# A change to a kernel

A Trainium2 kernel in Tile for eight cores. Each change is traced through the code before it is run; then its result is given, and at the end why.

## The inputs

From the reference program:

~~~python
kernel_name = 'mk_conv_seq_d1_conv_nchw512_372756'
_drawn_inputs = setup_float32
def setup_float32(seed: int = 0):
    np.random.seed(seed)
    _w = jnp.asarray
    def _rec_inputs():
        import jax
        import jax.numpy as jnp
        _gk = jax.random.key(0)
        x = 7.22e-05 + 1 * jax.random.normal(jax.random.fold_in(_gk, 1), (16, 512, 32, 32), jnp.float32)
        return x
    x = _rec_inputs()
    def _L0_conv_setup():
        import jax, jax.numpy as jnp
        import numpy as np
        NUM_GROUPS = 32
        EPS = 1e-06
        NUM_HEADS = 8
        def group_norm32(x, gamma, beta):
            b, c, h, w = x.shape
            xf = x.astype(jnp.float32).reshape(b, NUM_GROUPS, -1)
            mean = xf.mean(axis=-1, keepdims=True)
            var = xf.var(axis=-1, keepdims=True)
            xn = ((xf - mean) * jax.lax.rsqrt(var + EPS)).reshape(b, c, h, w)
            xn = xn * gamma[None, :, None, None] + beta[None, :, None, None]
            return xn.astype(x.dtype)
        key = jax.random.key(0)
        ks = jax.random.split(key, 4)
        b, c, h, w = (16, 512, 32, 32)
        x = jax.random.normal(ks[0], (b, c, h, w), dtype=jnp.float32)
        w_qkv = jax.random.normal(ks[1], (3 * c, c), dtype=jnp.float32) * (1.0 / np.sqrt(c))
        b_qkv = jnp.zeros((3 * c,), dtype=jnp.float32)
        w_proj = jax.random.normal(ks[2], (c, c), dtype=jnp.float32) * (1.0 / np.sqrt(c))
        b_proj = jnp.zeros((c,), dtype=jnp.float32)
        gamma = jnp.ones((c,), dtype=jnp.float32)
        beta = jnp.zeros((c,), dtype=jnp.float32)
        return {'x': x, 'w_qkv': w_qkv, 'b_qkv': b_qkv, 'w_proj': w_proj, 'b_proj': b_proj, 'gamma': gamma, 'beta': beta}
    _L0_conv_all = _L0_conv_setup()
    _L0_conv_in = {k: v for k, v in _L0_conv_all.items() if k in ('w_qkv', 'b_qkv', 'w_proj', 'b_proj', 'gamma', 'beta', )}
    del _L0_conv_all
    return {
        "x": x,
        "L0_conv_w_qkv": _L0_conv_in["w_qkv"],
        "L0_conv_b_qkv": _L0_conv_in["b_qkv"],
        "L0_conv_w_proj": _L0_conv_in["w_proj"],
        "L0_conv_b_proj": _L0_conv_in["b_proj"],
        "L0_conv_gamma": _L0_conv_in["gamma"],
        "L0_conv_beta": _L0_conv_in["beta"],
    }
def setup_float32(seed=0):
    import zlib
    import numpy as np
    out = dict(_drawn_inputs(seed))
    spreads = {'L0_conv_b_qkv': (0.0, 0.1),
     'L0_conv_b_proj': (0.0, 0.1),
     'L0_conv_gamma': (1.0, 0.2),
     'L0_conv_beta': (0.0, 0.1)}
    factors = {}
    for name, (base, spread) in spreads.items():
        noise = np.random.default_rng([zlib.crc32(name.encode()), seed]).standard_normal(out[name].shape)
        drawn = base * np.exp(spread * noise) if base else spread * noise
        out[name] = jnp.asarray(drawn.astype(out[name].dtype))
    for name, factor in factors.items():
        out[name] = (out[name] * factor).astype(out[name].dtype)
    return out
def setup_inputs():
    return {k: jnp.asarray(v).astype(jnp.bfloat16) for k, v in setup_float32(0).items()}
~~~

## The kernel

This version passes the check below.

~~~python
import concourse.bass as bass
import concourse.tile as tile
from concourse import mybir
from concourse.masks import make_identity
from concourse.libnrt import PhysicalAddress
from concourse.kernels.custom_comms.operand import get_peer_info
BF = mybir.dt.bfloat16
F32 = mybir.dt.float32
ACT = mybir.ActivationFunctionType
OP = mybir.AluOpType
ET = mybir.EngineType
L2P = {PhysicalAddress.from_phys(p).to_logical(): PhysicalAddress.from_phys(p) for p in range(128)}
NB = 2
NT = 4
HW = 1024
SCALE = 0.125
EPS = 1e-6
SLICES = {0: [(0, 512), (512, 512)], 1: [(0, 512), (512, 256), (768, 256)]}
def input_shard_spec():
    return {"x": (("core_a", "core_b", "hbm"), None, None, None)}
class Step:
    __slots__ = ("b", "si", "n0", "ns", "pair", "ms", "unit")
class Unit:
    __slots__ = ("b", "si", "n0", "ns", "pair", "steps", "idx", "ptiles")
def build_units():
    units = []
    for b in range(NB):
        combos = []
        for si, (n0, ns) in enumerate(SLICES[b]):
            for pair in range(4):
                combos.append((si, n0, ns, pair))
        for si, n0, ns, pair in combos:
            u = Unit()
            u.b, u.si, u.n0, u.ns, u.pair, u.idx = b, si, n0, ns, pair, len(units)
            u.steps = []
            u.ptiles = {}
            units.append(u)
    steps = []
    for u in units:
        per = 512 // u.ns
        for m0 in range(0, 8, per):
            s = Step()
            s.b, s.si, s.n0, s.ns, s.pair, s.unit = u.b, u.si, u.n0, u.ns, u.pair, u
            s.ms = list(range(m0, m0 + per))
            u.steps.append(len(steps))
            steps.append(s)
    return units, steps
def kernel(tc, ins, outs):
    nc = tc.nc
    out = outs[0]
    x, wqkv, bqkv = ins["x"], ins["L0_conv_w_qkv"], ins["L0_conv_b_qkv"]
    wproj, bproj = ins["L0_conv_w_proj"], ins["L0_conv_b_proj"]
    gamma, beta = ins["L0_conv_gamma"], ins["L0_conv_beta"]
    units, steps = build_units()
    pieces = [(b, si, n0, ns) for b in range(NB) for si, (n0, ns) in enumerate(SLICES[b])]
    land = {}
    for b, si, n0, ns in pieces:
        land[b, si] = nc.dram_tensor(f"land_{b}_{si}", [8, 128, NT * ns], BF)
    from contextlib import ExitStack
    with ExitStack() as st:
        def pool(name, bufs=1, **kw):
            return st.enter_context(tc.tile_pool(name=name, bufs=bufs, **kw))
        const = pool("const")
        psS = pool("psS", 2, space=bass.MemoryType.PSUM)
        psM = pool("psM", 4, space=bass.MemoryType.PSUM)
        ppool = pool("ppool", 34)
        work = pool("work", 2)
        opool = pool("opool", 3)
        xs = [const.tile([128, NT, HW], BF, name=f"x{b}") for b in range(NB)]
        xn = [const.tile([128, NT, HW], BF, name=f"xn{b}") for b in range(NB)]
        wT = const.tile([128, NT, 1536], BF, name="wT")
        wpT = const.tile([128, NT, 512], BF, name="wpT")
        qk = [[const.tile([128, 2, HW], BF, name=f"qk{b}_{p}") for p in range(4)] for b in range(NB)]
        vv = [[const.tile([128, 8, 65], BF, name=f"v{b}_{m}") for m in range(8)] for b in range(NB)]
        ident = const.tile([128, 128], BF, name="ident")
        gmat = const.tile([128, 128], F32, name="gmat")
        par = const.tile([24, 128], BF, name="par")
        parT = const.tile([128, 24], F32, name="parT")
        bvb = const.tile([128, 512], BF, name="bvb")
        rzall = const.tile([128, 128], F32, name="rzall")
        def xsrc(b, t):
            return x[b, t * 128:(t + 1) * 128].rearrange("p h w -> p (h w)")
        for t in range(NT):
            nc.sync.dma_start(out=xs[0][:, t], in_=xsrc(0, t))
        nc.gpsimd.dma_start(out=par[0:4], in_=gamma.rearrange("(t p) -> t p", p=128))
        nc.gpsimd.dma_start(out=par[4:8], in_=beta.rearrange("(t p) -> t p", p=128))
        nc.gpsimd.dma_start(out=par[8:12], in_=bproj.rearrange("(t p) -> t p", p=128))
        nc.gpsimd.dma_start(out=par[12:24], in_=bqkv.rearrange("(t p) -> t p", p=128))
        for k in range(NT):
            nc.sync.dma_start(out=wT[:, k, 0:1024], in_=wqkv[0:1024, k * 128:(k + 1) * 128], transpose=True)
        for k in range(NT):
            nc.sync.dma_start(out=wT[:, k, 1024:1536], in_=wqkv[1024:1536, k * 128:(k + 1) * 128], transpose=True)
        for k in range(NT):
            nc.sync.dma_start(out=wpT[:, k, :], in_=wproj[:, k * 128:(k + 1) * 128], transpose=True)
        nc.sync.dma_start(out=bvb[:], in_=bqkv[1024:1536].rearrange("(a n) -> a n", a=1).to_broadcast([128, 512]))
        nc.sync.dma_start(out=xs[1][:], in_=x[1].rearrange("(t p) h w -> p t (h w)", p=128))
        st.enter_context(tc.manual_schedule(engines={ET.PE, ET.DVE, ET.Activation, ET.Pool}))
        make_identity(nc, ident[:])
        nc.gpsimd.memset(gmat[:], 1.0 / 16)
        nc.gpsimd.affine_select(out=gmat[:].rearrange("p (g j) -> p g j", j=16), in_=gmat[:].rearrange("p (g j) -> p g j", j=16),
                                pattern=[[-16, 8], [0, 16]], compare_op=OP.is_ge, fill=0.0, base=0, channel_multiplier=1)
        nc.gpsimd.affine_select(out=gmat[:].rearrange("p (g j) -> p g j", j=16), in_=gmat[:].rearrange("p (g j) -> p g j", j=16),
                                pattern=[[16, 8], [0, 16]], compare_op=OP.is_ge, fill=0.0, base=15, channel_multiplier=-1)
        for b in range(NB):
            for m in range(8):
                nc.gpsimd.memset(vv[b][m][:, :, 64:65], 1.0)
        def mm_tile(shape, dtype, name):
            return psM.tile(shape, dtype, name=name, tag="mm")
        wm = const.tile([128, 512], BF, name="wm")
        nc.vector.memset(wm[:], 0.0)
        epst = const.tile([128, 1], F32, name="epst")
        nc.vector.memset(epst[:], EPS)
        sq = const.tile([128, 1], F32, name="sq")
        nc.scalar.activation(sq[:], epst[:], ACT.Sqrt)
        def warm(n):
            wps = mm_tile([128, 512], F32, "wps")
            for i in range(n):
                nc.tensor.matmul(wps[:], wm[:, 0:128], wm[:], start=True, stop=True)
        warm(24)
        ptp = mm_tile([128, 24], BF, "ptp")
        nc.tensor.transpose(ptp[:], par[:], ident[0:24, 0:24])
        gT, bT, bpT, bqT = parT[:, 0:4], parT[:, 4:8], parT[:, 8:12], parT[:, 12:24]
        st2s = [const.tile([128, NT + 1, 2], F32, name=f"st2_{b}") for b in range(NB)]
        abt = [const.tile([128, 2, NT], F32, name=f"ab{b}") for b in range(NB)]
        def stat_tiles(b, halves):
            bss = {}
            for t, hs in halves:
                bss[t] = work.tile([128, 2, 6], F32, name=f"bs{t}")
                for h in hs:
                    nc.vector.bn_stats(bss[t][:, h], xs[b][:, t, h * 512:(h + 1) * 512])
            for t, hs in halves:
                nc.vector.bn_aggr(st2s[b][:, t], bss[t][:, 0:len(hs)].rearrange("p a f -> p (a f)"))
            for t, hs in halves:
                mt = st2s[b][:, t, 0:1]
                nc.vector.scalar_tensor_tensor(st2s[b][:, t, 1:2], mt, mt, st2s[b][:, t, 1:2], op0=OP.mult, op1=OP.add)
                if len(hs) == 1:
                    nc.vector.tensor_scalar(st2s[b][:, t], st2s[b][:, t], 0.5, None, op0=OP.mult)
        def stat_act(b, t, col, lo):
            junk = work.tile([128, HW], BF, name="junk")
            src = xs[b][:, t, lo:HW]
            nc.scalar.activation(junk[:, lo:HW], src, ACT.Identity, scale=1.0 / HW, accum_out=st2s[b][:, col, 0:1])
            nc.scalar.activation(junk[:, lo:HW], src, ACT.Square, scale=1.0 / 32, accum_out=st2s[b][:, col, 1:2])
        def stat_fin(b):
            st2 = st2s[b]
            gp = mm_tile([128, NT, 2], F32, "gp")
            nc.tensor.matmul(gp[:].rearrange("p t k -> p (t k)"), gmat[:], st2[:, 0:NT].rearrange("p t k -> p (t k)"), start=True, stop=(b == 1))
            if b == 0:
                nc.tensor.matmul(gp[:, NT - 1], gmat[:], st2[:, NT], start=False, stop=True)
            gs = work.tile([128, NT, 2], F32, name="gs")
            nc.vector.tensor_copy(gs[:], gp[:])
            var = work.tile([128, NT], F32, name="var")
            nc.vector.tensor_tensor(var[:], gs[:, :, 0], gs[:, :, 0], op=OP.mult)
            nc.vector.tensor_tensor(var[:], gs[:, :, 1], var[:], op=OP.subtract)
            rstd = work.tile([128, NT], F32, name="rstd")
            if b == 0:
                nc.vector.tensor_scalar(var[:], var[:], 0.0, None, op0=OP.max)
                nc.scalar.activation(rstd[:], var[:], ACT.Sqrt, bias=epst[:])
                nc.vector.reciprocal(rstd[:], rstd[:])
            else:
                nc.vector.tensor_scalar(var[:], var[:], 0.0, EPS, op0=OP.max, op1=OP.add)
                ri = rstd[:].bitcast(mybir.dt.int32)
                nc.vector.tensor_scalar(ri, var[:].bitcast(mybir.dt.int32), 1, None, op0=OP.logical_shift_right)
                nc.vector.tensor_scalar(ri, ri, -1, 0x5F3759DF, op0=OP.mult, op1=OP.add)
                tmp = work.tile([128, NT], F32, name="tmp")
                for _ in range(3):
                    nc.gpsimd.tensor_tensor(tmp[:], rstd[:], rstd[:], op=OP.mult)
                    nc.gpsimd.tensor_tensor(tmp[:], tmp[:], var[:], op=OP.mult)
                    nc.gpsimd.tensor_scalar(tmp[:], tmp[:], -0.5, 1.5, op0=OP.mult, op1=OP.add)
                    nc.gpsimd.tensor_tensor(rstd[:], rstd[:], tmp[:], op=OP.mult)
            a, bb = abt[b][:, 0], abt[b][:, 1]
            eng = nc.vector if b == 0 else nc.gpsimd
            eng.tensor_tensor(a, rstd[:], gT, op=OP.mult)
            eng.tensor_tensor(bb, gs[:, :, 0], a, op=OP.mult)
            eng.tensor_tensor(bb, bT, bb, op=OP.subtract)
        def xnorm(b, t):
            a, bb = abt[b][:, 0], abt[b][:, 1]
            if b == 0 and t == 1:
                nc.scalar.activation(xn[b][:, t], xs[b][:, t], ACT.Identity, bias=bb[:, t:t + 1], scale=a[:, t:t + 1])
            elif b == 0:
                nc.vector.tensor_scalar(xn[b][:, t], xs[b][:, t], a[:, t:t + 1], bb[:, t:t + 1], op0=OP.mult, op1=OP.add)
            else:
                nc.gpsimd.tensor_scalar(xn[b][:, t], xs[b][:, t], a[:, t:t + 1], bb[:, t:t + 1], op0=OP.mult, op1=OP.add)
        stat_act(0, 1, 1, 0)
        stat_act(0, 3, 4, 512)
        stat_tiles(0, [(0, (0, 1)), (2, (0, 1)), (3, (0,))])
        nc.vector.tensor_copy(parT[:], ptp[:])
        stat_fin(0)
        warm(9)
        for t in (0, 2, 3, 1):
            xnorm(0, t)
        KORD = (0, 2, 3, 1)
        def f_qk(b, pair, which, half):
            def go():
                ps = mm_tile([128, 512], F32, "qkps")
                ot = which * 4 + pair
                for k in KORD:
                    nc.tensor.matmul(ps[:], wT[:, k, ot * 128:(ot + 1) * 128], xn[b][:, k, half * 512:(half + 1) * 512],
                                     start=(k == KORD[0]), stop=(k == KORD[-1]))
                nc.vector.tensor_scalar(qk[b][pair][:, which, half * 512:(half + 1) * 512], ps[:], bqT[:, ot:ot + 1], None, op0=OP.add)
            return go
        def f_v(b, m):
            def go():
                ps = mm_tile([128, 512], F32, "vps")
                for k in range(NT):
                    nc.tensor.matmul(ps[:], xn[b][:, k, m * 128:(m + 1) * 128], wT[:, k, 1024:1536],
                                     start=(k == 0), stop=(k == NT - 1))
                nc.vector.tensor_tensor(vv[b][m][:, :, 0:64], ps[:].rearrange("p (h d) -> p h d", d=64),
                                        bvb[:].rearrange("p (h d) -> p h d", d=64), op=OP.add)
            return go
        o_tiles = {}
        oT_tiles = {}
        avs = {}
        zoff = [0]
        def f_av(u, e, j):
            nt = u.ns // 128
            def go():
                if j == 0:
                    avs[u.idx, e] = mm_tile([128, 512], F32, "av")
                av = avs[u.idx, e]
                for m in range(8):
                    pt, off = u.ptiles[m]
                    nc.tensor.matmul(av[:, j * 65:(j + 1) * 65], pt[:, e, off + j * 128: off + (j + 1) * 128],
                                     vv[u.b][m][:, u.pair * 2 + e, :], start=(m == 0), stop=(m == 7))
                if j == nt - 1:
                    z0 = zoff[0]
                    zoff[0] += nt
                    if e == 0:
                        o_tiles[u.idx] = opool.tile([128, nt, 128], BF, name="o", tag="o")
                    rz = rzall[:, z0:z0 + nt].rearrange("p (n a) -> p n a", a=1)
                    avv = av[:, 0:nt * 65].rearrange("p (n d) -> p n d", d=65)
                    nc.vector.reciprocal(rz, avv[:, :, 64:65])
                    nc.vector.tensor_tensor(o_tiles[u.idx][:, :, e * 64:(e + 1) * 64], avv[:, :, 0:64],
                                            rz.to_broadcast([128, nt, 64]), op=OP.mult)
            return go
        def f_tr(u):
            nt = u.ns // 128
            def go():
                key = (u.b, u.si)
                if key not in oT_tiles:
                    oT_tiles[key] = opool.tile([128, 4, u.ns], BF, name=f"oT{u.ns}", tag="oT")
                tp = mm_tile([128, u.ns], BF, "trps")
                for j in range(nt):
                    nc.tensor.transpose(tp[:, j * 128:(j + 1) * 128], o_tiles[u.idx][:, j], ident[:])
                nc.vector.tensor_copy(oT_tiles[key][:, u.pair], tp[:])
            return go
        y_tiles = {}
        def f_proj(b, si, n0, ns, ct):
            def go():
                key = (b, si)
                if ct == 0:
                    y_tiles[key] = opool.tile([128, NT, ns], BF, name=f"y{ns}", tag="y")
                ps = mm_tile([128, ns], F32, "pjps")
                for k in range(NT):
                    nc.tensor.matmul(ps[:], wpT[:, k, ct * 128:(ct + 1) * 128], oT_tiles[key][:, k], start=(k == 0), stop=(k == NT - 1))
                nc.vector.scalar_tensor_tensor(y_tiles[key][:, ct], ps[:], bpT[:, ct:ct + 1], xs[b][:, ct, n0:n0 + ns], op0=OP.add, op1=OP.add)
                if ct == NT - 1:
                    send(b, si, n0, ns)
            return go
        piece_no = {(b, si): i for i, (b, si, _, _) in enumerate(pieces)}
        cc = st.enter_context(tc.collective(replica_groups=[list(range(8))], shared_outs=[l[:] for l in land.values()], sems=len(pieces)))
        first = [True]
        def send(b, si, n0, ns):
            recv = cc.sems[piece_no[b, si]]
            y = y_tiles[b, si]
            ld = land[b, si]
            for arm in tc.SwitchCoreId(engines=[ET.Pool, ET.SP], n=128):
                r = arm.logical % 8
                base = arm.logical - r
                if r != 0:
                    pi = get_peer_info(arm.pa, L2P[base])
                    cc.remote_dma(ld[r], y[:].rearrange("p t n -> p (t n)"), remote_sem=recv, pid=pi.peer_pid,
                                  routing_id=pi.peer_routing_id, dma_engine_mask=pi.peer_dma_mask)
                else:
                    if first[0]:
                        cc.wait_entry_barrier(synchronizes=[])
                    tot = sum(bin(get_peer_info(L2P[base + q], arm.pa).peer_dma_mask).count("1") for q in range(1, 8))
                    nc.sync.dma_start(out=out[b].rearrange("(t p) h w -> p t (h w)", p=128)[:, :, n0:n0 + ns], in_=y[:])
                    cc.wait_inc(recv, tot, acquire=[ld[:]])
                    for q in range(1, 8):
                        nc.sync.dma_start(out=out[q * 2 + b].rearrange("(t p) h w -> p t (h w)", p=128)[:, :, n0:n0 + ns],
                                          in_=ld[q].rearrange("p (t n) -> p t n", t=NT))
            first[0] = False
        MM = 0.263
        fill = []
        avq = []
        other = {}
        nsteps = len(steps)
        first_unit = {}
        for u in units:
            first_unit.setdefault((u.b, u.pair), u.steps[0])
        bstart = {0: 0, 1: min(u.steps[0] for u in units if u.b == 1)}
        vdone = [0, 0]
        def add(rel, dl, cost, fn, vb=None):
            fill.append([rel, dl, len(fill), cost, fn, vb])
        B1REL = 30
        half1 = {}
        for u in units:
            if u.n0 >= 512:
                half1.setdefault((u.b, u.pair), u.steps[0])
        for b in range(NB):
            for pair in range(4):
                st0 = first_unit[b, pair]
                for half in range(2):
                    for which in (1, 0):
                        if b == 0 and pair == 0 and half == 0:
                            continue
                        dl = half1[b, pair] - 3 if (half == 1 and which == 0) else st0 + 4 * half - 3
                        add(0 if b == 0 else B1REL, dl, 4 * MM, f_qk(b, pair, which, half))
            for m in range(8):
                add(0 if b == 0 else B1REL, bstart[b] + 10 + m, 4 * MM, f_v(b, m), b)
        lastu = {}
        for u in units:
            lastu[u.b, u.si] = u
            end = u.steps[-1] + 1
            nt = u.ns // 128
            n = len(u.steps)
            for e in range(2):
                for j in range(nt):
                    i = len(avq)
                    avq.append((end, i + (n + 2 if i >= 64 else max(16, min(24, 24 - (i - 16) * 8 // 24))), u, f_av(u, e, j), e == 1 and j == nt - 1))
        for t in range(NT):
            other.setdefault(12 + 3 * t, []).append(lambda t=t: stat_tiles(1, [(t, (0, 1))]))
        other.setdefault(24, []).append(lambda: stat_fin(1))
        for t in range(NT):
            other.setdefault(25, []).append(lambda t=t: xnorm(1, t))
        S = {}
        def emit_qk(s):
            stp = steps[s]
            t = psS.tile([128, 2, 512], F32, name="s", tag="s")
            S[s] = t
            for i, m in enumerate(stp.ms):
                for e in range(2):
                    q = qk[stp.b][stp.pair]
                    nc.tensor.matmul(t[:, e, i * stp.ns:(i + 1) * stp.ns], q[64 * e:64 * e + 64, 1, m * 128:(m + 1) * 128],
                                     q[64 * e:64 * e + 64, 0, stp.n0:stp.n0 + stp.ns], start=True, stop=True)
        def emit_exp(s):
            stp = steps[s]
            p = ppool.tile([128, 2, 512], BF, name="p", tag="p")
            nc.scalar.activation(p[:], S[s][:], ACT.Exp, scale=SCALE)
            for i, m in enumerate(stp.ms):
                stp.unit.ptiles[m] = (p, i * stp.ns)
        PAV, PQK, SW = 0.27, 0.27, 0.22
        future = {}
        for u in units:
            e = max(a[1] for a in avq if a[2] is u)
            future["tr", u.idx] = (e + 2, u.ns // 128 * 0.066)
            if lastu[u.b, u.si] is u:
                for ct in range(4):
                    future["pj", u.b, u.si, ct] = (e + 4 + ct * u.ns // 512, 4 * MM * u.ns / 512)
        def rate(s):
            items = [(a[1], PAV) for a in avq] + [(f[1], f[3]) for f in fill] + list(future.values())
            items.sort()
            best, w = 0.0, 0.0
            for d, c in items:
                w += c
                best = max(best, w / max(1, (min(d, nsteps) - s) // 2 + 1))
            return best
        later = []
        def emit_av(s):
            _, _, u, fn, last = avq.pop(0)
            later.append((1, fn))
            if last:
                d, c = future.pop(("tr", u.idx))
                add(s + 1, s + 2, c, f_tr(u))
                if lastu[u.b, u.si] is u:
                    for ct in range(4):
                        d, c = future.pop(("pj", u.b, u.si, ct))
                        add(s + 3, s + 4 + ct * u.ns // 512, c, f_proj(u.b, u.si, u.n0, u.ns, ct))
        for which in (1, 0):
            f_qk(0, 0, which, 0)()
        emit_qk(0)
        emit_qk(1)
        budget = 0.0
        for s in range(1, nsteps, 2):
            emit_exp(s - 1)
            emit_exp(s)
            budget = min(budget, 0.6) + rate(s)
            for q in (s - 1, s):
                for fn in other.pop(q, []):
                    fn()
            while True:
                cand = [f for f in fill if f[0] <= s]
                f = min(cand, key=lambda f: (f[1], f[2])) if cand else None
                a = avq[0] if avq and avq[0][0] <= s - 1 and vdone[avq[0][2].b] == 8 else None
                if f is not None and (f[1] <= s or (budget >= f[3] * 0.6 and not (a and a[1] <= f[1]))):
                    fill.remove(f)
                    if f[5] is not None:
                        vdone[f[5]] += 1
                    later.append((2 if f[3] < 0.4 else 0, f[4]))
                    budget -= f[3]
                elif a is not None and (a[1] <= s or budget >= PAV / 2):
                    emit_av(s)
                    budget -= PAV
                else:
                    break
            for _, fn in sorted(later, key=lambda it: it[0]):
                fn()
            later.clear()
            for q in (s + 1, s + 2):
                if q < nsteps:
                    emit_qk(q)
        while avq:
            emit_av(nsteps)
        for _, fn in later:
            fn()
        for f in sorted(fill, key=lambda f: (f[1], f[2])):
            f[4]()
~~~

## The check

Each version is built for the chip and then run in the instruction-level simulator with its race detector on. The run must end, and the outputs must be finite and agree with the reference within bounds. A version can fail by a data race, a semaphore race, a deadlock, NaN or inf, wrong values, a read of memory that it has not written, or a refusal by the build. The simulator fills memory that was never written with NaN and refuses most reads of bytes that still belong to an earlier tile. Tile gives a tile its slot at its first write; tiles of one tag take their slots in the order in which the code first writes them, while other ready work may be reordered; a deadlock over slots is found when the kernel is built.

## Change 1, to the kernel above

~~~diff
--- before.py
+++ after.py
@@ -198,39 +198,96 @@
                                      start=(k == KORD[0]), stop=(k == KORD[-1]))
                 nc.vector.tensor_scalar(qk[b][pair][:, which, half * 512:(half + 1) * 512], ps[:], bqT[:, ot:ot + 1], None, op0=OP.add)
             return go
-        def f_v(b, m):
-            def go():
-                ps = mm_tile([128, 512], F32, "vps")
-                for k in range(NT):
-                    nc.tensor.matmul(ps[:], xn[b][:, k, m * 128:(m + 1) * 128], wT[:, k, 1024:1536],
-                                     start=(k == 0), stop=(k == NT - 1))
+        sync = mybir.DependencyInfo(mybir.DependencyClass.Sync, mybir.DependencyReason.DATA)
+        fscr = const.tile([1, 1], F32, name="fscr")
+        def fence(mms):
+            f = nc.vector.memset(fscr[:], 0.0)
+            for m in mms:
+                tc.add_manual_dep(f.ins, m.ins.name, sync, reason="row tiles share a bank")
+            return f
+        def after(mm, f):
+            tc.add_manual_dep(mm.ins, f.ins.name, sync, reason="row tiles share a bank")
+        def f_pair(items, name):
+            state = {}
+            def go(ph):
+                if ph == 0:
+                    state["ps"] = [mm_tile([128, 512], F32, name) for _ in range(2)]
+                ps = state["ps"]
+                last = [None, None]
+                for ki in range(NT):
+                    for e in range(2):
+                        r = 64 * (e ^ ph)
+                        k, lhsT, rhs, ncol = items[e][0](ki)
+                        mm = nc.tensor.matmul(ps[e][:, 0:ncol], lhsT[r:r + 64], rhs[r:r + 64], start=(ph == 0 and ki == 0), stop=(ph == 1 and ki == NT - 1))
+                        last[e] = mm
+                        if ph == 1 and ki == 0:
+                            after(mm, state["fence"])
+                if ph == 0:
+                    state["fence"] = fence(last)
+                else:
+                    for e in range(2):
+                        items[e][1](ps[e])
+            return go
+        def i_qk(b, pair, which, half):
+            ot = which * 4 + pair
+            def mm(ki):
+                k = KORD[ki]
+                return k, wT[:, k, ot * 128:(ot + 1) * 128], xn[b][:, k, half * 512:(half + 1) * 512], 512
+            def ev(ps):
+                nc.vector.tensor_scalar(qk[b][pair][:, which, half * 512:(half + 1) * 512], ps[:], bqT[:, ot:ot + 1], None, op0=OP.add)
+            return mm, ev
+        def i_v(b, m):
+            def mm(k):
+                return k, xn[b][:, k, m * 128:(m + 1) * 128], wT[:, k, 1024:1536], 512
+            def ev(ps):
                 nc.vector.tensor_tensor(vv[b][m][:, :, 0:64], ps[:].rearrange("p (h d) -> p h d", d=64),
                                         bvb[:].rearrange("p (h d) -> p h d", d=64), op=OP.add)
-            return go
+            return mm, ev
         o_tiles = {}
         oT_tiles = {}
+        y_tiles = {}
+        zoff = [0]
+        def i_proj(b, si, n0, ns, ct):
+            key = (b, si)
+            def mm(k):
+                return k, wpT[:, k, ct * 128:(ct + 1) * 128], oT_tiles[key][:, k], ns
+            def ev(ps):
+                if ct == 0:
+                    y_tiles[key] = opool.tile([128, NT, ns], BF, name=f"y{ns}", tag="y")
+                nc.vector.scalar_tensor_tensor(y_tiles[key][:, ct], ps[:, 0:ns], bpT[:, ct:ct + 1], xs[b][:, ct, n0:n0 + ns], op0=OP.add, op1=OP.add)
+                if ct == NT - 1:
+                    send(b, si, n0, ns)
+            return mm, ev
         avs = {}
-        zoff = [0]
-        def f_av(u, e, j):
+        def f_av(u, ph, j):
             nt = u.ns // 128
             def go():
-                if j == 0:
-                    avs[u.idx, e] = mm_tile([128, 512], F32, "av")
-                av = avs[u.idx, e]
+                if ph == 0 and j == 0:
+                    avs[u.idx] = {"ps": [mm_tile([128, 512], F32, "av") for _ in range(2)]}
+                av = avs[u.idx]["ps"]
+                last = [None, None]
                 for m in range(8):
                     pt, off = u.ptiles[m]
-                    nc.tensor.matmul(av[:, j * 65:(j + 1) * 65], pt[:, e, off + j * 128: off + (j + 1) * 128],
-                                     vv[u.b][m][:, u.pair * 2 + e, :], start=(m == 0), stop=(m == 7))
-                if j == nt - 1:
+                    for e in range(2):
+                        r = 64 * (e ^ ph)
+                        mm = nc.tensor.matmul(av[e][:, j * 65:(j + 1) * 65], pt[r:r + 64, e, off + j * 128: off + (j + 1) * 128],
+                                              vv[u.b][m][r:r + 64, u.pair * 2 + e, :], start=(ph == 0 and m == 0 and j == 0),
+                                              stop=(ph == 1 and m == 7 and j == nt - 1))
+                        last[e] = mm
+                        if ph == 1 and m == 0 and j == 0:
+                            after(mm, avs[u.idx]["fence"])
+                if ph == 0 and j == nt - 1:
+                    avs[u.idx]["fence"] = fence(last)
+                if ph == 1 and j == nt - 1:
                     z0 = zoff[0]
-                    zoff[0] += nt
-                    if e == 0:
-                        o_tiles[u.idx] = opool.tile([128, nt, 128], BF, name="o", tag="o")
-                    rz = rzall[:, z0:z0 + nt].rearrange("p (n a) -> p n a", a=1)
-                    avv = av[:, 0:nt * 65].rearrange("p (n d) -> p n d", d=65)
-                    nc.vector.reciprocal(rz, avv[:, :, 64:65])
-                    nc.vector.tensor_tensor(o_tiles[u.idx][:, :, e * 64:(e + 1) * 64], avv[:, :, 0:64],
-                                            rz.to_broadcast([128, nt, 64]), op=OP.mult)
+                    zoff[0] += 2 * nt
+                    o_tiles[u.idx] = opool.tile([128, nt, 128], BF, name="o", tag="o")
+                    for e in range(2):
+                        rz = rzall[:, z0 + e * nt:z0 + (e + 1) * nt].rearrange("p (n a) -> p n a", a=1)
+                        avv = av[e][:, 0:nt * 65].rearrange("p (n d) -> p n d", d=65)
+                        nc.vector.reciprocal(rz, avv[:, :, 64:65])
+                        nc.vector.tensor_tensor(o_tiles[u.idx][:, :, e * 64:(e + 1) * 64], avv[:, :, 0:64],
+                                                rz.to_broadcast([128, nt, 64]), op=OP.mult)
             return go
         def f_tr(u):
             nt = u.ns // 128
@@ -238,23 +295,14 @@
                 key = (u.b, u.si)
                 if key not in oT_tiles:
                     oT_tiles[key] = opool.tile([128, 4, u.ns], BF, name=f"oT{u.ns}", tag="oT")
-                tp = mm_tile([128, u.ns], BF, "trps")
+                tp = [mm_tile([128, nt, 64], BF, "trps") for _ in range(2)]
                 for j in range(nt):
-                    nc.tensor.transpose(tp[:, j * 128:(j + 1) * 128], o_tiles[u.idx][:, j], ident[:])
-                nc.vector.tensor_copy(oT_tiles[key][:, u.pair], tp[:])
-            return go
-        y_tiles = {}
-        def f_proj(b, si, n0, ns, ct):
-            def go():
-                key = (b, si)
-                if ct == 0:
-                    y_tiles[key] = opool.tile([128, NT, ns], BF, name=f"y{ns}", tag="y")
-                ps = mm_tile([128, ns], F32, "pjps")
-                for k in range(NT):
-                    nc.tensor.matmul(ps[:], wpT[:, k, ct * 128:(ct + 1) * 128], oT_tiles[key][:, k], start=(k == 0), stop=(k == NT - 1))
-                nc.vector.scalar_tensor_tensor(y_tiles[key][:, ct], ps[:], bpT[:, ct:ct + 1], xs[b][:, ct, n0:n0 + ns], op0=OP.add, op1=OP.add)
-                if ct == NT - 1:
-                    send(b, si, n0, ns)
+                    for h in range(2):
+                        r = slice(64 * h, 64 * h + 64)
+                        nc.tensor.transpose(tp[h][:, j], o_tiles[u.idx][r, j], ident[r, r])
+                dst = oT_tiles[key][:, u.pair].rearrange("p (n h c) -> p n h c", h=2, c=64)
+                for h in range(2):
+                    nc.vector.tensor_copy(dst[:, :, h], tp[h][:])
             return go
         piece_no = {(b, si): i for i, (b, si, _, _) in enumerate(pieces)}
         cc = st.enter_context(tc.collective(replica_groups=[list(range(8))], shared_outs=[l[:] for l in land.values()], sems=len(pieces)))
@@ -298,26 +346,28 @@
             if u.n0 >= 512:
                 half1.setdefault((u.b, u.pair), u.steps[0])
         for b in range(NB):
+            need = {}
             for pair in range(4):
                 st0 = first_unit[b, pair]
-                for half in range(2):
-                    for which in (1, 0):
-                        if b == 0 and pair == 0 and half == 0:
-                            continue
-                        dl = half1[b, pair] - 3 if (half == 1 and which == 0) else st0 + 4 * half - 3
-                        add(0 if b == 0 else B1REL, dl, 4 * MM, f_qk(b, pair, which, half))
-            for m in range(8):
-                add(0 if b == 0 else B1REL, bstart[b] + 10 + m, 4 * MM, f_v(b, m), b)
+                need[pair, 1, 0] = need[pair, 0, 0] = st0
+                need[pair, 1, 1] = st0 + 4
+                need[pair, 0, 1] = half1[b, pair]
+            groups = [((0, 1, 0), (0, 0, 0)), ((0, 1, 1), (1, 1, 0)), ((1, 0, 0), (1, 1, 1)), ((2, 1, 0), (2, 0, 0)), ((2, 1, 1), (3, 1, 0)),
+                      ((3, 0, 0), (3, 1, 1)), ((0, 0, 1), (1, 0, 1)), ((2, 0, 1), (3, 0, 1))]
+            for g in groups[1 if b == 0 else 0:]:
+                add(0 if b == 0 else B1REL, min(need[k] for k in g) - 2, 4 * MM, f_pair([i_qk(b, *k) for k in g], "qkps"))
+            for m in range(0, 8, 2):
+                add(0 if b == 0 else B1REL, bstart[b] + 11 + m, 4 * MM, f_pair([i_v(b, m), i_v(b, m + 1)], "vps"), b)
         lastu = {}
         for u in units:
             lastu[u.b, u.si] = u
             end = u.steps[-1] + 1
             nt = u.ns // 128
             n = len(u.steps)
-            for e in range(2):
+            for ph in range(2):
                 for j in range(nt):
                     i = len(avq)
-                    avq.append((end, i + (n + 2 if i >= 64 else max(16, min(24, 24 - (i - 16) * 8 // 24))), u, f_av(u, e, j), e == 1 and j == nt - 1))
+                    avq.append((end, i + (n + 2 if i >= 64 else max(16, min(24, 24 - (i - 16) * 8 // 24))), u, f_av(u, ph, j), ph * nt + j))
         for t in range(NT):
             other.setdefault(12 + 3 * t, []).append(lambda t=t: stat_tiles(1, [(t, (0, 1))]))
         other.setdefault(24, []).append(lambda: stat_fin(1))
@@ -343,65 +393,87 @@
         future = {}
         for u in units:
             e = max(a[1] for a in avq if a[2] is u)
-            future["tr", u.idx] = (e + 2, u.ns // 128 * 0.066)
             if lastu[u.b, u.si] is u:
-                for ct in range(4):
-                    future["pj", u.b, u.si, ct] = (e + 4 + ct * u.ns // 512, 4 * MM * u.ns / 512)
+                for ct in range(0, 4, 2):
+                    future["pj", u.b, u.si, ct] = (e + 6 + ct * u.ns // 512, 4 * MM * u.ns / 512)
         def rate(s):
-            items = [(a[1], PAV) for a in avq] + [(f[1], f[3]) for f in fill] + list(future.values())
+            items = [(a[1], PAV) for a in avq] + list(future.values())
+            for f in fill:
+                items += [(f[1] - 2, f[3]), (f[1], f[3])]
+            items += [(s, o[3]) for o in opened]
             items.sort()
             best, w = 0.0, 0.0
             for d, c in items:
                 w += c
                 best = max(best, w / max(1, (min(d, nsteps) - s) // 2 + 1))
             return best
-        later = []
-        def emit_av(s):
-            _, _, u, fn, last = avq.pop(0)
-            later.append((1, fn))
-            if last:
-                d, c = future.pop(("tr", u.idx))
-                add(s + 1, s + 2, c, f_tr(u))
-                if lastu[u.b, u.si] is u:
-                    for ct in range(4):
-                        d, c = future.pop(("pj", u.b, u.si, ct))
-                        add(s + 3, s + 4 + ct * u.ns // 512, c, f_proj(u.b, u.si, u.n0, u.ns, ct))
+        opened = []
+        pend_tr = []
+        def unit_done(u, s):
+            pend_tr.append(u)
+            if lastu[u.b, u.si] is u:
+                for ct in range(0, 4, 2):
+                    d, c = future.pop(("pj", u.b, u.si, ct))
+                    add(s + 3, s + 4 + ct * u.ns // 512, c, f_pair([i_proj(u.b, u.si, u.n0, u.ns, ct + q) for q in range(2)], "pjps"))
         for which in (1, 0):
             f_qk(0, 0, which, 0)()
         emit_qk(0)
         emit_qk(1)
         budget = 0.0
-        for s in range(1, nsteps, 2):
-            emit_exp(s - 1)
-            emit_exp(s)
+        for s in range(1, nsteps + 20, 2):
+            drain = s >= nsteps
+            if not drain:
+                emit_exp(s - 1)
+                emit_exp(s)
+            elif not (avq or fill or opened or pend_tr):
+                break
             budget = min(budget, 0.6) + rate(s)
             for q in (s - 1, s):
                 for fn in other.pop(q, []):
                     fn()
+            fills, av, trs = [], [], []
+            while opened:
+                f = opened.pop(0)
+                fills.append((f, 1))
+                budget -= f[3]
+                if f[5] is not None:
+                    vdone[f[5]] += 2
+            trs = list(pend_tr)
+            pend_tr.clear()
+            nopen = 0
+            closed = False
             while True:
-                cand = [f for f in fill if f[0] <= s]
+                cand = [f for f in fill if f[0] <= s and nopen == 0 and len(fills) < 2]
                 f = min(cand, key=lambda f: (f[1], f[2])) if cand else None
-                a = avq[0] if avq and avq[0][0] <= s - 1 and vdone[avq[0][2].b] == 8 else None
-                if f is not None and (f[1] <= s or (budget >= f[3] * 0.6 and not (a and a[1] <= f[1]))):
+                a = avq[0] if avq and avq[0][0] <= s - 1 and vdone[avq[0][2].b] == 8 and not closed and len(av) < 6 else None
+                if f is not None and (drain or f[1] - 2 <= s or (not fills and budget >= f[3] * 0.6 and not (a and a[1] <= f[1] - 2))):
                     fill.remove(f)
-                    if f[5] is not None:
-                        vdone[f[5]] += 1
-                    later.append((2 if f[3] < 0.4 else 0, f[4]))
+                    fills.append((f, 0))
+                    nopen += 1
+                    opened.append(f)
                     budget -= f[3]
-                elif a is not None and (a[1] <= s or budget >= PAV / 2):
-                    emit_av(s)
+                elif a is not None and (drain or a[1] <= s or budget >= PAV / 2):
+                    avq.pop(0)
+                    av.append(a)
                     budget -= PAV
+                    if a[4] == 2 * a[2].ns // 128 - 1:
+                        closed = True
+                        unit_done(a[2], s)
                 else:
                     break
-            for _, fn in sorted(later, key=lambda it: it[0]):
-                fn()
-            later.clear()
+            nph = 0
+            while nph < len(av) and av[nph][4] < av[nph][2].ns // 128:
+                nph += 1
+            first_av = [] if trs else (av[:nph] if 0 < nph < len(av) else av)
+            rest_av = av if trs else (av[nph:] if 0 < nph < len(av) else [])
+            for u in trs:
+                f_tr(u)()
+            for a in first_av:
+                a[3]()
+            for f, ph in fills:
+                f[4](ph)
+            for a in rest_av:
+                a[3]()
             for q in (s + 1, s + 2):
                 if q < nsteps:
                     emit_qk(q)
-        while avq:
-            emit_av(nsteps)
-        for _, fn in later:
-            fn()
-        for f in sorted(fill, key=lambda f: (f[1], f[2])):
-            f[4]()
~~~

### Trace

1. The diff in order.
 - `f_v`, `f_proj` and the old `f_av` go. `f_qk` stays for the prologue.
 - `fence`/`after` add a DVE `memset` of `fscr` [1,1] and manual dependencies.
 - `f_pair` splits two products into 64-row halves in two phases. It holds two tiles of tag "mm" from phase 0 to phase 1.
 - `f_av` does the same with two [128,512] tiles and one start flag per bank. `rzall` is now cut as `2 * nt` columns per unit.
 - `f_tr` uses two [128,nt,64] BF tiles and 64-row transposes.
 - The fill list becomes eight groups per batch plus four V pairs, with new deadlines.
 - The step loop opens a pair in one trip and finishes it in the next. `unit_done`, `pend_tr` and a drain of up to ten trips replace `emit_av`.

2. Row tiles and banks. In `f_pair`, `r = 64 * (e ^ ph)`: phase 0 writes `ps[0]` from rows 0-63 and `ps[1]` from rows 64-127, and phase 1 swaps them. Do two row tiles write one bank at once? The Trainium skill's PSUM page says that different row tiles may not access one bank together. The phase-1 first matmuls carry `after(mm, state["fence"])`, and the fence depends on the last matmul of both banks. Matmuls complete in program order on TensorE by the skill's tensor page, so the last one covers the phase. This closes.

3. Written bits. `start=(ph == 0 and m == 0 and j == 0)` clears a bank once. For j=1, columns 65:130 find clear bits and overwrite; m=1..7 and phase 1 then add. The old form restarted per j over disjoint columns. For nt=4, 260 fp32 columns take 1040 bytes of 2048. The values are sound.

4. Transposes. `o_tiles[u.idx][r, j]` is [64,128], and the output `tp[h][:, j]` is [128,64]. The identity is `ident[r, r]`, a 64x64 identity on the same rows. Each h has its own bank, and runs of 64 BF elements are even. `dst[:, :, h]` places column h*64+c, matching the token order. Legal and correct.

5. Four "mm" slots. Can an open pair and an open `av` block a third user? In a trip, transposes run first, when the previous unit is closed: 2 (pair) + 2 (tr) = 4. `fills` holds the phase-1 entry before the new phase-0 entry, so the new pair takes released slots. `rest_av` comes after that. The separate user is `gp` of `stat_fin(1)`, emitted at s=25 before everything else; a pair open there with an open `av` would need five. Step 7 must give the state at the end of s=23.

6. Deadlines for batch 0. Units have 8 steps, so pair p starts at step 8p and K half 1 is needed at 8p+4. `min(need) - 2` gives:
 - G1 ((0,1,1),(1,1,0)): 2.
 - G2 ((1,0,0),(1,1,1)): 6.
 - G3 ((2,1,0),(2,0,0)): 14.
 - G4 ((2,1,1),(3,1,0)): min(20,24)-2 = 18.
 - G5 ((3,0,0),(3,1,1)): 22.
 - G6: 30. G7: 46.
 - V pairs: 11, 13, 15, 17.
 Batch 1 is released at 30.

7. The selection by hand. A candidate needs `nopen == 0 and len(fills) < 2`, so at most one pair opens per trip, and it finishes in the next. It is forced when `f[1] - 2 <= s`; otherwise it needs `not fills`. The smallest deadline is taken.
 - s=1: G1 opens (0 <= 1). s=3: G1 phase 1; G2 is not forced (4 <= 3 is false) and `fills` is non-empty.
 - s=5: G2 opens. s=7: G2 phase 1; V0 has 9 <= 7, false.
 - s=9: V0 opens. s=11: V0 phase 1, V1 opens (11 <= 11).
 - s=13: V1 phase 1, G3 opens (12 <= 13, deadline 14 before V2's 15).
 - s=15: G3 phase 1, V2 opens.
 - s=17: V2 phase 1. V3 (17) and G4 (18) are both forced; V3 wins and sets `nopen` to 1.
 - s=19: V3 phase 1, G4 opens with phase 0 only.
 - s=21: G4 phase 1, G5 opens. s=23: G5 phase 1; G6 is not forced (28 <= 23 is false).
 At s=25 no pair is open, so `gp` needs at most a third slot. The question of step 5 closes there.
 The budget cannot change this order: each opening is forced, and when one is not forced, `fills` is non-empty or the candidate waits.

8. Is each Q and K half written before `emit_qk` reads it? The end of trip s emits steps s+1 and s+2.
 - s=3 emits 4 and 5, which need K half 1 of pair 0; G1 phase 1 ran in that trip. Good.
 - s=7 emits 8, needing pair 1; G2 finished there. Good.
 - s=15 emits 16, needing pair 2 half 0; G3 finished there. Good.
 - s=19 emits 20 and 21. Step 20 is pair 2, m=4, and reads `q[64 * e:64 * e + 64, 1, m * 128:(m + 1) * 128]`, columns 512:640 of plane 1 of `qk[0][2]`. Their only writer is the `ev` of `i_qk(0, 2, 1, 1)`, the first item of G4, and `f_pair` calls `items[e][1](ps[e])` only when `ph` is 1. That is s=21.
 So the reads of steps 20 and 21 (columns 512:640 and 640:768) precede the writer in the code. `qk` tiles belong to `const`, each named and used once, with no earlier writer of these bytes.

9. Could Tile order the later write ahead of the read? Dependencies follow the traced order, so the later eviction becomes a write after the read, and PE and DVE are under `manual_schedule`. At s=21, G4's phase 1 runs before `emit_qk(22)`, so only steps 20 and 21 are hit. That is certain on every schedule, since the Python order is fixed.

10. The other places. `o`, `oT` and `y` are created before their use, and `f_pair` for the projection is queued at s+3 after the transposes of the following trip. `rzall` receives the same 128 columns: 8 units of 8, 4 of 8, 8 of 4. Nothing earlier than step 8 appears.

11. Forecast: the fault met is the read of 256 never-written columns of K for batch 0, pair 2. A refusal over slots would come earlier, at build time, but the counted trips hold within four. The unwritten bytes are NaN in the simulator; the cause is the unwritten read.

Verdict before the run: it reads memory that it has not written, or goes out of bounds (chance of passing: 4 in 100).

### Result

The version read memory that it had not written, or went out of bounds.

~~~text
concourse.bass_interp.WorkerFailure: Worker process crashed during simulation: 1 (exit code 1), 2 (exit code 1), 3 (exit code 1), 4 (exit code 1), 5 (exit code 1), 6 (exit code 1), 7 (exit code 1), 8 (exit code 1)
Worker 1 raised RuntimeError: Attempt to read data for sbuf tensor v0_6_132 (id: 26) accessed memory that's partially uninitialized
(The other workers' errors are in this exception's `raised`, and on stderr.)
~~~

## Trying a fix

The message says that `v0_6` is partly unwritten: its ones column is set, columns 0:64 are not. The trip at s=19 pops V pair (6, 7) from `opened` and raises `vdone[0]` to 8 before any code of that phase is emitted. Unit 0 ended at 8, so AV work passes the gate. With no transposes, `first_av` is emitted ahead of `fills`, and its m=6 product reads `vv[0][6]` before `ev` writes it. The early `vdone[f[5]] += 2` set this off; it belongs after phase 1. Step 8 found a second fault in the same trip: G4 stays open across `emit_qk(20)`. Batch 1 has the same crowding at 81 to 84. A pair whose deadline has come must therefore finish before `emit_qk`, with any open pair closed first to free its slots.

~~~diff
--- before.py
+++ after.py
@@ -437,6 +437,4 @@
                 fills.append((f, 1))
                 budget -= f[3]
-                if f[5] is not None:
-                    vdone[f[5]] += 2
             trs = list(pend_tr)
             pend_tr.clear()
@@ -473,6 +471,23 @@
             for f, ph in fills:
                 f[4](ph)
+                if ph == 1 and f[5] is not None:
+                    vdone[f[5]] += 2
             for a in rest_av:
                 a[3]()
+            due = sorted([f for f in fill if f[0] <= s and f[1] <= s], key=lambda f: (f[1], f[2]))
+            if due or any(f[1] <= s for f in opened):
+                for f in opened:
+                    f[4](1)
+                    budget -= f[3]
+                    if f[5] is not None:
+                        vdone[f[5]] += 2
+                opened.clear()
+                for f in due:
+                    fill.remove(f)
+                    f[4](0)
+                    f[4](1)
+                    budget -= 2 * f[3]
+                    if f[5] is not None:
+                        vdone[f[5]] += 2
             for q in (s + 1, s + 2):
                 if q < nsteps:
~~~

AV work now passes its gate only after all V evictions are in the code. A Q/K deadline is its first need minus 2, so the closing block writes G4 before step 20. Live "mm" tiles stay at four: two for AV, two for one pair. G5 still closes at s=23, so `gp` finds a slot. The remaining risks are a slot wait in later trips or an untested fault of the row tiles that the early stop hid. Chance of passing: 77 in 100.

The patched version passed the check.

The run confirms both mends together; neither was tested alone, and the patched version was not run on a chip. It cures the fault: AV work waits for its batch's V evictions, and a due pair closes before `emit_qk`. Given up is the gap between the two phases, for pairs closed early. The message names only `v0_6`; "its ones column is set" comes from the code. The slot for `gp` still rests on no pair being open at s=25.

## Why change 1 failed

The rule, from the check, is that a matmul's read of SBUF bytes never written is refused. The gate counter has to stand for writers emitted ahead of the reads that it lets through. In the first kernel `vdone` also rose on selection, but `sorted(later, ...)` put V (key 0) before AV (key 1), so the early count did no harm.

The trip is a recount. The first AV item's deadline is 24, so at s=19 it is not forced. `rate(19)` is at least 4.2: four entries of 1.052 are due by step 20. V3 and G4 take 2.1 of it, the budget carried in is not negative, and the rest exceeds `PAV / 2`, so AV items are taken.

The second rule is that a K half must be evicted before the scores that read it are emitted. The first kernel gave that half of pair 2 the deadline 16 + 4 - 3 = 17 and finished it in its own trip. Two phases in two trips lost this.

On a chip the matmuls would take stale bytes, since the code puts the read first: harm.

The trace in hindsight. Right outcome, wrong cause first: the trace named batch 0, pair 2's K columns 512:768, but the fault met was the V tile. Steps 6 to 8 recount correctly, and the K read at s=19 stands in the code, yet it is emitted after the V read of the same trip.

Step 10 is false: "Nothing earlier than step 8 appears"; the AV read at s=19 comes earlier. Step 11 is false: "the fault met is the read of 256 never-written columns of K". The trace did not follow `vdone` against `first_av`. Step 1 says "eight groups per batch"; that is false for batch 0, where `groups[1 if b == 0 else 0:]` leaves seven, the ones step 6 lists. The outcome does not turn on it.

The patched version also removes the K read: by recount G4 opens at s=19 and its phase 1 is emitted in the same trip, before `emit_qk(20)`. Reaching simulation settles step 5's slot doubt for the failing version, and the pass settles it for the patched version.

To carry over. When emission is reordered around a readiness counter, check that the counter stands only for writers emitted ahead of the reads that it lets through, and trace the first trip in which the counter opens the gate.
